# A change to a kernel

A Trainium2 kernel in Tile for eight cores. Each change is traced through the code before it is run; then its result is given, and at the end why.

## The inputs

From the reference program:

~~~python
kernel_name = 'mk_seq_postln_d1_jaxref_r4_454550'
~~~

The reference program's inputs, by name, type and shape, before any split over the cores:

~~~text
L0_attn_x: bfloat16 [8, 1024, 256]
L0_attn_W_in: bfloat16 [256, 1024]
L0_attn_W_conv: bfloat16 [512, 3]
L0_attn_W_x: bfloat16 [512, 48]
L0_attn_W_dt: bfloat16 [16, 512]
L0_attn_b_dt: bfloat16 [512]
L0_attn_A_log: bfloat16 [512, 16]
L0_attn_D_param: bfloat16 [512]
L0_attn_W_out: bfloat16 [512, 256]
L0_ffn_router_w: bfloat16 [8, 256]
L0_ffn_wg: bfloat16 [8, 256, 1024]
L0_ffn_wu: bfloat16 [8, 256, 1024]
L0_ffn_wd: bfloat16 [8, 1024, 256]
~~~

## The kernel

This version passes the check below.

~~~python
import concourse.bass as bass
import concourse.tile as tile
from concourse import mybir
from concourse.kernels.custom_comms.operand import get_peer_info
from concourse.libnrt import ArmIdentity
F32 = mybir.dt.float32
F16 = mybir.dt.float16
BF16 = mybir.dt.bfloat16
I32 = mybir.dt.int32
U32 = mybir.dt.uint32
ALU = mybir.AluOpType
ACTF = mybir.ActivationFunctionType
AX = mybir.AxisListType
PSUM = bass.MemoryType.PSUM
DRAM = bass.MemoryType.DRAM
L = 1024
NT = 8
D = 256
DI = 512
NB = 4
NS = 16
NE = 8
FF = 1024
CAP = 1280
NBLK = CAP // 128
NC = 8
NTOK = NC * L
GROUPS = [list(range(8))]
ROOT = {ArmIdentity(k, n=128).logical: ArmIdentity(k, n=128).pa for k in range(128)}
CORES = ("core_a", "core_b", "hbm")
def input_shard_spec():
    return {
        "L0_attn_x": (CORES, None, None),
        "L0_ffn_wg": (CORES, None, None),
        "L0_ffn_wu": (CORES, None, None),
        "L0_ffn_wd": (CORES, None, None),
    }
def _after(tc, later, earlier):
    tc.add_manual_dep(later.ins, earlier.ins.name,
                      mybir.DependencyInfo(mybir.DependencyClass.Sync, mybir.DependencyReason.DATA), reason="order")
def kernel(tc, ins, outs):
    nc = tc.nc
    out = outs[0]
    x_in = ins["L0_attn_x"]
    V, S, G, T = nc.vector, nc.scalar, nc.gpsimd, nc.tensor
    with tc.tile_pool(name="const", bufs=1) as cp, tc.tile_pool(name="dram", bufs=1, space=DRAM) as dp:
        id16 = cp.tile([128, 128], F16, name="id16")
        idb = cp.tile([128, 128], BF16, name="idb")
        tri = cp.tile([128, 128], F16, name="tri")
        ones16 = cp.tile([128, 128], F16, name="ones16")
        iota_l = cp.tile([128, 128], F16, name="iota_l")
        iota_e = cp.tile([128, NE], F32, name="iota_e")
        tokid = cp.tile([128, NC * NT, 1], F16, name="tokid")
        pidf = cp.tile([128, 1], F32, name="pidf")
        koff = cp.tile([128, 7], F32, name="koff")
        koffs = cp.tile([128, 7, 7], F32, name="koffs")
        thr0 = cp.tile([128, 1], F32, name="thr0")
        exb = cp.tile([128, 2 * NC * NT + 1], F32, name="exb")
        onesf = cp.tile([128, 2 * NC * NT], F32, name="onesf")
        thi = cp.tile([128, NBLK], F16, name="thi")
        xb = cp.tile([128, NT, D], BF16, name="xb")
        yg = cp.tile([128, NB, L], F16, name="yg")
        wout = cp.tile([128, NB, D], F16, name="wout")
        rwT = cp.tile([128, 2, NE], F16, name="rwT")
        wg = cp.tile([128, 2, FF], BF16, name="wg")
        wu = cp.tile([128, 2, FF], BF16, name="wu")
        wd = cp.tile([128, 8, D], BF16, name="wd")
        epsc = cp.tile([128, 1], F32, name="epsc")
        xall = dp.tile([NTOK, D], F16, name="xall")
        eall = dp.tile([NE * CAP, D], F16, name="eall")
        crow = dp.tile([NS, L], F16, name="crow")
        ET = mybir.EngineType
        with tc.tile_pool(name="post", bufs=1) as qp:
            st = qp.tile([128, NT, 6], F32, name="st")
            mv = qp.tile([128, NT, 2], F32, name="mv")
            rstd = qp.tile([128, NT], F32, name="rstd")
            nmr = qp.tile([128, NT], F32, name="nmr")
            tw = qp.tile([128, NT, 2], F32, name="tw")
            ixf = qp.tile([128, NT, 2], F32, name="ixf")
            keys = qp.tile([128, NC, NT], F32, name="keys")
            key = qp.tile([128, NE, NT], F32, name="key")
            oh = qp.tile([128, 2, NT, NE], F32, name="oh")
            x1 = qp.tile([128, NT, D], F16, name="x1")
            with tc.tile_pool(name="s6", bufs=1) as sp, tc.tile_pool(name="sc", bufs=3) as wp, \
                    tc.tile_pool(name="s6ps", bufs=1, space=PSUM) as ps, \
                    tc.manual_schedule(engines={ET.PE, ET.Activation, ET.DVE, ET.Pool}):
                delta = sp.tile([128, NB, L], F32, name="delta")
                u16 = sp.tile([128, NB, L], F16, name="u16")
                duT = [sp.tile([128, NT, 128], F16, name=f"duT{b}") for b in range(NB)]
                cbc = [sp.tile([128, 4, L], F16, name=f"cbc{q}") for q in range(3)]
                diag = [sp.tile([128, NT, 128], F16, name=f"diag{n}") for n in range(NS)]
                ddiag = sp.tile([128, NB, 128], F16, name="ddiag")
                aneg = sp.tile([128, NB, NS], F32, name="aneg")
                bs = sp.tile([128, NT, NS], F32, name="bs")
                bs16 = sp.tile([128, NT, NS], F16, name="bs16")
                cs = sp.tile([128, NT, NS], F32, name="cs")
                cdiag = {n: sp.tile([128, NT, 128], F16, name=f"cdiag{n}") for n in (3, 12)}
                xdh = sp.tile([48, L], F16, name="xdh")
                wdth = sp.tile([16, DI], F16, name="wdth")
                vf = sp.tile([128, 2, NB], F32, name="vf")
                wob = sp.tile([128, NB, D], BF16, name="wob")
                rwb = sp.tile([NE, D], BF16, name="rwb")
                rwh = sp.tile([NE, D], F16, name="rwh")
                alog = sp.tile([128, NB, NS], BF16, name="alog")
                vecs = sp.tile([128, 2, NB], BF16, name="vecs")
                wdt = sp.tile([16, DI], BF16, name="wdt")
                win = sp.tile([128, 2, 2 * DI], BF16, name="win")
                xTb = sp.tile([128, 2, L], BF16, name="xTb")
                def psum_full(tag, name):
                    return ps.tile([128, L], F32, name=name, tag=tag, bufs=2 if tag == "mm" else 1)
                def mm_res(b, tag):
                    pr = psum_full(tag, "pr")
                    for hf in range(2):
                        for k in range(2):
                            T.matmul(pr[:, hf * 512:(hf + 1) * 512], win[:, k, DI + b * 128:DI + (b + 1) * 128],
                                     xTb[:, k, hf * 512:(hf + 1) * 512], start=(k == 0), stop=(k == 1))
                    return pr
                def mm_delta(b, tag):
                    pd = psum_full(tag, "pd")
                    for hf in range(2):
                        T.matmul(pd[:, hf * 512:(hf + 1) * 512], wdth[:, b * 128:(b + 1) * 128], xdh[0:16, hf * 512:(hf + 1) * 512], start=True, stop=True)
                    return pd
                with tc.tile_pool(name="pre", bufs=1) as rp:
                    wz = rp.tile([128, 512], F16, name="wz")
                    wcb = rp.tile([128, DI // 2, 3], BF16, name="wcb")
                    wcp = rp.tile([128, 2, 3], BF16, name="wcp")
                    wcf = rp.tile([128, 2, 3], F32, name="wcf")
                    wx = rp.tile([128, NB, 48], BF16, name="wx")
                    wxh = rp.tile([128, NB, 48], F16, name="wxh")
                    blob = sp.tile([128, 4 * L], F16, name="blob", tag="c3")
                    wj = blob[:, 0:3 * DI].rearrange("p (k j c) -> p k j c", k=2, j=3)
                    xTh = blob[:, 3 * DI:3 * DI + 2 * (L + 2)].rearrange("p (k l) -> p k l", k=2)
                    wconv = ins["L0_attn_W_conv"]
                    nc.scalar.dma_start(alog[:], ins["L0_attn_A_log"].rearrange("(k p) n -> p k n", p=128))
                    for hf in range(2):
                        nc.sync.dma_start(xb[:, hf * 4:hf * 4 + 4], x_in[0, hf * 512:(hf + 1) * 512, :].rearrange("(t p) d -> p t d", p=128))
                    nc.sync.dma_start(win[:], ins["L0_attn_W_in"].rearrange("(k p) d -> p k d", p=128))
                    nc.sync.dma_start(wcb[:], wconv[DI // 2:, :].rearrange("d j -> (d j)")[None, :].broadcast_to([128, 3 * DI // 2]).rearrange("p (d j) -> p d j", j=3))
                    nc.sync.dma_start(wcp[:], wconv[0:DI // 2, :].rearrange("(k p) j -> p k j", p=128))
                    nc.sync.dma_start(wx[:], ins["L0_attn_W_x"].rearrange("(k p) c -> p k c", p=128))
                    nc.sync.dma_start(wdt[:], ins["L0_attn_W_dt"][:, :])
                    nc.sync.dma_start(vecs[:, 0], ins["L0_attn_b_dt"].rearrange("(k p) -> p k", p=128), allow_slow_non_contiguous=True)
                    nc.sync.dma_start(vecs[:, 1], ins["L0_attn_D_param"].rearrange("(k p) -> p k", p=128), allow_slow_non_contiguous=True)
                    nc.sync.dma_start(wob[:], ins["L0_attn_W_out"].rearrange("(k p) d -> p k d", p=128))
                    nc.sync.dma_start(rwb[:], ins["L0_ffn_router_w"][:, :])
                    S.activation(aneg[:], alog[:], ACTF.Exp)
                    S.preload_act_table_set("silu_and_others")
                    V.memset(ones16[:], 1.0)
                    V.memset(wz[:], 0.0)
                    G.affine_select(id16[:], ones16[:], pattern=[[-1, 128]], compare_op=ALU.is_equal, fill=0.0, base=0, channel_multiplier=1)
                    V.tensor_copy(idb[:], id16[:])
                    V.memset(epsc[:], 1e-5)
                    V.tensor_scalar(aneg[:], aneg[:], -1.0, None, ALU.mult)
                    V.memset(xTh[:, :, 0:2], 0.0)
                    warm = psum_full("mm", "warm")
                    for i in range(10):
                        T.matmul(warm[:, 0:512], ones16[:], wz[:], start=True, stop=True)
                    ptx = [ps.tile([128, 2, 512], BF16, name="ptx", tag="py", bufs=2) for _ in range(2)]
                    for hf in range(2):
                        for k in range(2):
                            for t in range(hf * 4, hf * 4 + 4):
                                T.transpose(ptx[hf][:, k, (t % 4) * 128:(t % 4 + 1) * 128], xb[:, t, k * 128:(k + 1) * 128], idb[:])
                        V.tensor_copy(xTb[:, :, hf * 512:(hf + 1) * 512], ptx[hf][:])
                        S.copy(xTh[:, :, 2 + hf * 512: 2 + (hf + 1) * 512], ptx[hf][:])
                    for k in range(2):
                        for j in range(3):
                            (G if k else V).tensor_tensor(wj[:, k, j], win[:, k, DI // 2:DI], wcb[:, :, j], ALU.mult)
                    V.tensor_copy(wcf[:], wcp[:])
                    V.tensor_copy(wxh[:], wx[:])
                    V.tensor_copy(wdth[:], wdt[:])
                    V.tensor_copy(vf[:], vecs[:])
                    G.affine_select(tri[:], ones16[:], pattern=[[1, 128]], compare_op=ALU.is_gt, fill=0.0, base=0, channel_multiplier=-1)
                    G.iota(iota_l[:], pattern=[[1, 128]], base=0, channel_multiplier=0, allow_small_or_imprecise_dtypes=True)
                    G.iota(iota_e[:], pattern=[[1, NE]], base=0, channel_multiplier=0, allow_small_or_imprecise_dtypes=True)
                    G.iota(tokid[:, :, 0], pattern=[[1, NC * NT]], base=0, channel_multiplier=0, allow_small_or_imprecise_dtypes=True)
                    G.iota(pidf[:], pattern=[[0, 1]], base=0, channel_multiplier=1, allow_small_or_imprecise_dtypes=True)
                    G.iota(koff[:], pattern=[[1, 7]], base=1, channel_multiplier=0, allow_small_or_imprecise_dtypes=True)
                    for it in range(7):
                        G.tensor_scalar(koffs[:, it], koff[:], 0.125 / 8 ** it, None, ALU.mult)
                    G.memset(thr0[:], 0.0)
                    G.memset(exb[:, 0:1], 1.0)
                    G.memset(onesf[:], 1.0)
                    G.iota(thi[:], pattern=[[1, NBLK]], base=1, channel_multiplier=0, allow_small_or_imprecise_dtypes=True)
                    for bb in range(NB):
                        G.tensor_scalar(ddiag[:, bb], id16[:], vf[:, 1, bb:bb + 1], None, ALU.mult)
                    praw = []
                    for b, tg in ((0, "mm"), (1, "aux")):
                        p = psum_full(tg, "praw")
                        for hf in range(2):
                            for k in range(2):
                                T.matmul(p[:, hf * 512:(hf + 1) * 512], win[:, k, b * 128:(b + 1) * 128],
                                         xTb[:, k, hf * 512:(hf + 1) * 512], start=(k == 0), stop=(k == 1))
                        praw.append(p)
                    def conv_half(pu, b, hf):
                        i = 0
                        for j in range(3):
                            for k in range(2):
                                T.matmul(pu, wj[:, k, j, (b - 2) * 128:(b - 1) * 128],
                                         xTh[:, k, hf * 512 + j: hf * 512 + j + 512], start=(i == 0), stop=(i == 5))
                                i += 1
                    pc2 = psum_full("mm", "pc2")
                    pc3 = [ps.tile([128, 512], F32, name="pc3", tag="py", bufs=2) for _ in range(2)]
                    for hf in range(2):
                        conv_half(pc2[:, hf * 512:(hf + 1) * 512], 2, hf)
                    for hf in range(2):
                        conv_half(pc3[hf][:], 3, hf)
                    acc = []
                    for b in range(2):
                        a_ = wp.tile([128, L], F32, name="cacc", tag="dA", bufs=6)
                        S.activation(a_[:], praw[b][:], ACTF.Copy, scale=wcf[:, b, 2:3])
                        acc.append(a_)
                    for b in range(2):
                        a_ = acc[b]
                        V.scalar_tensor_tensor(a_[:, 1:], praw[b][:, 0:L - 1], wcf[:, b, 1:2], a_[:, 1:], ALU.mult, ALU.add)
                        for c0, c1 in ((2, L),) if b == 0 else ((2, 512), (512, L)):
                            V.scalar_tensor_tensor(a_[:, c0:c1], praw[b][:, c0 - 2:c1 - 2], wcf[:, b, 0:1], a_[:, c0:c1], ALU.mult, ALU.add)
                    S.activation(u16[:, 0], acc[0][:], ACTF.Silu)
                    S.activation(u16[:, 2], pc2[:], ACTF.Silu)
                    for hf in range(2):
                        S.activation(u16[:, 3, hf * 512:(hf + 1) * 512], pc3[hf][:], ACTF.Silu)
                    for hf in range(2):
                        S.activation(u16[:, 1, hf * 512:(hf + 1) * 512], acc[1][:, hf * 512:(hf + 1) * 512], ACTF.Silu)
                    xd = [ps.tile([48, 512], F32, name="xd", tag="mm", bufs=2) for _ in range(2)]
                    for b in (0, 2, 3, 1):
                        for hf in range(2):
                            T.matmul(xd[hf][:], wxh[:, b], u16[:, b, hf * 512:(hf + 1) * 512], start=(b == 0), stop=(b == 1))
                    V.tensor_copy(xdh[:, 0:512], xd[0][:])
                    S.preload_act_table_set("softplus")
                    S.copy(xdh[:, 512:], xd[1][:])
                    nc.sync.dma_start(crow[:], xdh[32:48, :])
                    cbc.append(sp.tile([128, 4, L], F16, name="cbc3", tag="c3"))
                    for q in range(4):
                        nc.sync.dma_start(cbc[q][:], crow[q * 4:(q + 1) * 4, :][None].broadcast_to([128, 4, L]))
                    pd0 = mm_delta(0, "mm")
                    pbt = ps.tile([128, NT, 48], F16, name="pbt", tag="mm", bufs=2)
                    for t in range(NT):
                        T.transpose(pbt[:, t], xdh[:, t * 128:(t + 1) * 128], id16[0:48, 0:48])
                    wrm0 = psum_full("aux", "wrm0")
                    for i in range(5):
                        T.matmul(wrm0[:, 0:512], ones16[:], u16[:, 0, 0:512], start=True, stop=True)
                    for hf in range(2):
                        S.activation(delta[:, 0, hf * 512:(hf + 1) * 512], pd0[:, hf * 512:(hf + 1) * 512], ACTF.Softplus, bias=vf[:, 0, 0:1])
                    V.tensor_copy(bs16[:], pbt[:, :, 16:32])
                    V.tensor_copy(bs[:], bs16[:])
                    V.tensor_copy(cs[:], pbt[:, :, 32:48])
                def diag_dve(n):
                    V.tensor_tensor(diag[n][:], id16[:, None, :].broadcast_to([128, NT, 128]), bs16[:, :, n:n + 1].broadcast_to([128, NT, 128]), ALU.mult)
                def diag_pool(n, dst=None, src=bs):
                    G.affine_select((dst or diag[n])[:], src[:, :, n:n + 1].broadcast_to([128, NT, 128]), pattern=[[0, NT], [-1, 128]],
                                    compare_op=ALU.is_equal, fill=0.0, base=0, channel_multiplier=1)
                def du_part(b, du, hs):
                    V.tensor_tensor(du[:, hs], delta[:, b, hs], u16[:, b, hs], ALU.mult)
                def du_transposes(b, du, pt, ts):
                    for t in ts:
                        T.transpose(pt[:, t * 128:(t + 1) * 128], du[:, t * 128:(t + 1) * 128], id16[:])
                H0, H1 = slice(0, 512), slice(512, L)
                dAs, hs_, prs, pbs, pys = {}, {}, {}, {}, {}
                def exp_step(i):
                    b, n = divmod(i, NS)
                    dAs[i] = wp.tile([128, L], F32, name="dA", tag="dA", bufs=6)
                    S.activation(dAs[i][:], delta[:, b], ACTF.Exp, scale=aneg[:, b, n:n + 1])
                def dbu_step(i):
                    b, n = divmod(i, NS)
                    pbs[i] = psum_full("mm", "pbu")
                    for t in range(NT):
                        T.matmul(pbs[i][:, t * 128:(t + 1) * 128], duT[b][:, t], diag[n][:, t], start=True, stop=True)
                def y_step(i):
                    b, n = divmod(i, NS)
                    if n == 0:
                        pys[b] = [ps.tile([128, 512], F32, name="py", tag="py", bufs=2) for _ in range(2)]
                    for hf in range(2):
                        hs = slice(hf * 512, (hf + 1) * 512)
                        if n == 0:
                            T.matmul(pys[b][hf][:], ddiag[:, b], u16[:, b, hs], start=True, stop=False)
                        if i in TY:
                            for t in range(hf * 4, hf * 4 + 4):
                                T.matmul(pys[b][hf][:, (t % 4) * 128:(t % 4 + 1) * 128], prs[i][:, t * 128:(t + 1) * 128], cdiag[n][:, t], start=False, stop=False)
                        else:
                            T.matmul(pys[b][hf][:], id16[:], prs[i][:, hs], start=False, stop=(n == NS - 1))
                def gate(b, hf):
                    hs = slice(hf * 512, (hf + 1) * 512)
                    V.tensor_tensor(yg[:, b, hs], pys[b][hf][:], yg[:, b, hs], ALU.mult)
                def ty_step(i):
                    pt = ps.tile([128, L], F16, name="pth", tag="aux")
                    for t in range(NT):
                        T.transpose(pt[:, t * 128:(t + 1) * 128], hs_[i][:, t * 128:(t + 1) * 128], id16[:])
                    prs[i] = wp.tile([128, L], F16, name="hT", tag="prd", bufs=YLAG + 1)
                    S.copy(prs[i][:], pt[:])
                def diag_act(n):
                    for t in range(NT):
                        S.activation(diag[n][:, t], id16[:], ACTF.Copy, scale=bs[:, t, n:n + 1])
                for n in range(0, 6):
                    diag_pool(n)
                du0 = wp.tile([128, L], F16, name="du", tag="h", bufs=7)
                pt0 = [ps.tile([128, 512], F16, name="ptd0", tag="py", bufs=2) for _ in range(2)]
                for hs in (H0, H1):
                    du_part(0, du0, hs)
                for q, hs in enumerate((H0, H1)):
                    for t in range(4):
                        T.transpose(pt0[q][:, t * 128:(t + 1) * 128], du0[:, (q * 4 + t) * 128:(q * 4 + t + 1) * 128], id16[:])
                    V.tensor_copy(duT[0][:, q * 4:q * 4 + 4], pt0[q][:].rearrange("p (t d) -> p t d", t=4))
                dbu_step(0)
                dbu_step(1)
                pr0 = mm_res(0, "aux")
                pd1 = [ps.tile([128, 512], F32, name="pd1", tag="py", bufs=2) for _ in range(2)]
                for hf in range(2):
                    T.matmul(pd1[hf][:], wdth[:, 128:256], xdh[0:16, hf * 512:(hf + 1) * 512], start=True, stop=True)
                ELEAD = 5
                for i in range(ELEAD):
                    exp_step(i)
                POOL_DIAG = {0: 6, 1: 7, 3: 8, 4: 9, 5: 10, 7: 11, 8: 12}
                ACT_DIAG = {6: 14, 8: 13, 9: 15}
                CDIAG_AT = {12: 12, 15: 3}
                TY = {12, 19, 28, 35, 44, 51}
                DU_AT = {7: 1, 25: 2, 41: 3}
                DU_PE = {8: 1, 30: 2, 46: 3}
                YLAG = 4
                NU = NB * NS
                dus = {}
                group = {}
                for i in range(NU):
                    b, n = divmod(i, NS)
                    grp = 0 < b < NB - 1 and n == 9
                    if i % NS == YLAG and i > NS:
                        yb = wp.tile([128, L], F16, name="yb", tag="h", bufs=7)
                        for hf in range(2):
                            S.copy(yb[:, hf * 512:(hf + 1) * 512], pys[i // NS - 1][hf][:])
                    if i + ELEAD < NU and not (grp or i == 2 or i == 3):
                        exp_step(i + ELEAD)
                    if 0 < i < NU - 1:
                        dbu_step(i + 1)
                    if i == 1:
                        for hf in range(2):
                            S.activation(delta[:, 1, hf * 512:(hf + 1) * 512], pd1[hf][:], ACTF.Softplus, bias=vf[:, 0, 1:2])
                        S.activation(yg[:, 0], pr0[:], ACTF.Silu)
                    if i == 3:
                        for hf in range(2):
                            hs = slice(hf * 512, (hf + 1) * 512)
                            pr1 = ps.tile([128, 512], F32, name="pr1", tag="py", bufs=2)
                            for k in range(2):
                                T.matmul(pr1[:], win[:, k, DI + 128:DI + 256], xTb[:, k, hs], start=(k == 0), stop=(k == 1))
                            S.activation(yg[:, 1, hs], pr1[:], ACTF.Silu)
                        exp_step(i + ELEAD - 1)
                        exp_step(i + ELEAD)
                    if 0 < b < NB - 1 and n == 8:
                        pd = mm_delta(b + 1, "aux")
                        S.activation(delta[:, b + 1], pd[:], ACTF.Softplus, bias=vf[:, 0, b + 1:b + 2])
                    if grp:
                        pr = mm_res(b + 1, "aux")
                        S.activation(yg[:, b + 1], pr[:], ACTF.Silu)
                        exp_step(i + ELEAD)
                    if i in ACT_DIAG:
                        diag_act(ACT_DIAG[i])
                    h = hs_[i] = wp.tile([128, L], F16, name="h", tag="h", bufs=7)
                    scan = V.tensor_tensor_scan(h[:], dAs[i][:], pbs[i][:], 0.0, ALU.mult, ALU.add)
                    if i in POOL_DIAG:
                        diag_pool(POOL_DIAG[i])
                    if i in CDIAG_AT:
                        diag_pool(CDIAG_AT[i], cdiag[CDIAG_AT[i]], cs)
                    if i in DU_AT:
                        b = DU_AT[i]
                        dus[b] = wp.tile([128, L], F16, name="du", tag="h", bufs=7)
                        (V if b == 1 else G).tensor_tensor(dus[b][:], delta[:, b], u16[:, b], ALU.mult)
                    if i - 1 in TY:
                        ty_step(i - 1)
                    if i in DU_PE:
                        b = DU_PE[i]
                        pt = ps.tile([128, L], F16, name="ptd", tag="aux")
                        du_transposes(b, dus[b], pt, range(NT))
                        S.copy(duT[b][:], pt[:].rearrange("p (t d) -> p t d", t=NT))
                    if i % NS == YLAG + 1 and i > NS:
                        G.tensor_tensor(yg[:, i // NS - 1], yb[:], yg[:, i // NS - 1], ALU.mult)
                    if i in TY:
                        prs[i] = None
                    else:
                        prs[i] = wp.tile([128, L], F16, name="prd", tag="prd", bufs=YLAG + 1)
                    n = i % NS
                    if i in TY:
                        pass
                    elif i < NU - 1:
                        G.tensor_tensor(prs[i][:], h[:], cbc[n // 4][:, n % 4], ALU.mult)
                    else:
                        for hs in (H0, H1):
                            V.tensor_tensor(prs[i][:, hs], h[:, hs], cbc[n // 4][:, n % 4, hs], ALU.mult)
                    if i >= YLAG:
                        y_step(i - YLAG)
                    if i == NU - 1:
                        y_step(NU - 4)
                        y_step(NU - 3)
                    if i == 8:
                        for w_, nm, pat in ((wg, "L0_ffn_wg", "(k p) f -> p k f"), (wu, "L0_ffn_wu", "(k p) f -> p k f"), (wd, "L0_ffn_wd", "(k p) d -> p k d")):
                            _after(tc, nc.sync.dma_start(w_[:], ins[nm][0].rearrange(pat, p=128)), scan)
                    if i == 21:
                        S.copy(wout[:], wob[:])
                        S.copy(rwh[:], rwb[:])
                        prw = ps.tile([128, 2, NE], F16, name="prw", tag="aux")
                        for k in range(2):
                            T.transpose(prw[:, k], rwh[:, k * 128:(k + 1) * 128], id16[0:NE, 0:NE])
                        S.copy(rwT[:], prw[:])
                    if i == 59 or i == 63:
                        z = ps.tile([128, 4, D], F32, name="pz", tag="aux" if i == 59 else "mm", bufs=1 if i == 59 else 2)
                        for j in range(4):
                            t = (0 if i == 59 else 4) + j
                            T.matmul(z[:, j], idb[:], xb[:, t], start=(j % 2 == 0), stop=False)
                            for b in range(NB - 1):
                                T.matmul(z[:, j], yg[:, b, t * 128:(t + 1) * 128], wout[:, b], start=False, stop=False)
                        if i == 59:
                            z0 = z
                        else:
                            z1 = z
                S.preload_act_table_set("natural_log_exp_and_others")
                y_step(NU - 2)
                y_step(NU - 1)
                ptx1 = [ps.tile([128, 2, 512], F16, name="ptx1", tag="py", bufs=2) for _ in range(2)]
                x1T = wp.tile([128, 2, L], F16, name="x1T", tag="dA", bufs=6)
                pl = ps.tile([128, NT, NE], F32, name="pl", tag="mm", bufs=2)
                mx = wp.tile([128, NT, 8], F32, name="mx", tag="mx", bufs=1)
                ix = wp.tile([128, NT, 8], U32, name="ix", tag="ix", bufs=1)
                negm = wp.tile([128, NT], F32, name="negm", tag="negm", bufs=1)
                zs = (z0, z1)
                for g in range(2):
                    gate(NB - 1, g)
                    for j in range(4):
                        t = g * 4 + j
                        T.matmul(zs[g][:, j], yg[:, NB - 1, t * 128:(t + 1) * 128], wout[:, NB - 1], start=False, stop=(j % 2 == 1))
                def ln_stats(g):
                    for t in range(g * 4, g * 4 + 4):
                        V.bn_stats(st[:, t], zs[g][:, t % 4])
                    for t in range(g * 4, g * 4 + 4):
                        V.bn_aggr(mv[:, t], st[:, t])
                def ln_rstd(g):
                    gs = slice(g * 4, g * 4 + 4)
                    S.activation(rstd[:, gs], mv[:, gs, 1], ACTF.Ln, bias=epsc[:])
                    S.activation(rstd[:, gs], rstd[:, gs], ACTF.Exp, scale=-0.5)
                ln_stats(0)
                ln_stats(1)
                ln_rstd(0)
                G.tensor_scalar(negm[:, 0:4], mv[:, 0:4, 0], -1.0, None, ALU.mult)
                G.tensor_tensor(nmr[:, 0:4], negm[:, 0:4], rstd[:, 0:4], ALU.mult)
                for t in range(4):
                    S.activation(x1[:, t], zs[0][:, t], ACTF.Identity, scale=rstd[:, t:t + 1], bias=nmr[:, t:t + 1])
                    if t == 1:
                        ln_rstd(1)
                for t in range(4, 8):
                    V.tensor_scalar(x1[:, t], zs[1][:, t - 4], mv[:, t, 0:1], rstd[:, t:t + 1], ALU.subtract, ALU.mult)
                for g in range(2):
                    for j in range(4):
                        t = g * 4 + j
                        for k in range(2):
                            T.transpose(ptx1[g][:, k, j * 128:(j + 1) * 128], x1[:, t, k * 128:(k + 1) * 128], id16[:])
                    (V.tensor_copy if g else S.copy)(x1T[:, :, g * 512:(g + 1) * 512], ptx1[g][:])
                    for j in range(4):
                        t = g * 4 + j
                        for k in range(2):
                            T.matmul(pl[:, t], x1T[:, k, t * 128:(t + 1) * 128], rwT[:, k], start=(k == 0), stop=(k == 1))
                for t in range(NT):
                    V.max(mx[:, t], pl[:, t])
                for t in range(NT):
                    V.max_index(ix[:, t], mx[:, t], pl[:, t])
                ex = wp.tile([128, NT, 8], F32, name="ex", tag="ex", bufs=1)
                sm = wp.tile([128, NT], F32, name="sm", tag="sm", bufs=1)
                den = wp.tile([128, NT], F32, name="den", tag="den", bufs=1)
                fw = wp.tile([128, 2, NT, NE], F32, name="fw", tag="fw", bufs=1)
                V.tensor_tensor(ex[:], mx[:], mx[:, :, 0:1].broadcast_to([128, NT, 8]), ALU.subtract)
                S.activation(ex[:], ex[:], ACTF.Exp)
                V.tensor_copy(ixf[:], ix[:, :, 0:2])
                for k in range(2):
                    V.tensor_tensor(oh[:, k], iota_e[:, None, :].broadcast_to([128, NT, NE]), ixf[:, :, k:k + 1].broadcast_to([128, NT, NE]), ALU.is_equal)
                V.tensor_reduce(sm[:], ex[:], AX.X, ALU.add)
                V.scalar_tensor_tensor(den[:], sm[:], 1e-6, ex[:, :, 1], ALU.mult, ALU.add)
                V.tensor_scalar(den[:], den[:], 1.0, None, ALU.add)
                V.reciprocal(tw[:, :, 0], den[:])
                V.scalar_tensor_tensor(tw[:, :, 1], ex[:, :, 1], 1e-30, tw[:, :, 0], ALU.max, ALU.mult)
                for k in range(2):
                    V.tensor_tensor(fw[:, k], oh[:, k], tw[:, :, k:k + 1].broadcast_to([128, NT, NE]), ALU.mult)
                V.tensor_tensor(key[:].rearrange("p e t -> p t e"), fw[:, 0], fw[:, 1], ALU.add)
            with tc.tile_pool(name="post2", bufs=1) as q2:
                with tc.tile_pool(name="rps", bufs=1, space=PSUM) as ps:
                    with tc.collective(replica_groups=GROUPS, shared_outs=[keys[:], xall[:]], sems=2) as cc:
                        s0, s1 = cc.sems
                        i0 = cc.remote_dma_broadcast_einops(keys[:], key[:], remote_sem=s0, rearrange="R p S t -> S p R t")
                        cc.wait_inc(s0, i0, acquire=[keys[:]])
                        i1 = cc.remote_dma_broadcast_einops(xall[:].rearrange("(r t p) d -> r t p d", r=NC, t=NT), x1[:], remote_sem=s1, repeat="R p t d -> S R t p d")
                        cc.wait_inc(s1, i1, acquire=[xall[:]])
                    NCOL = NC * NT
                    NIT = 7
                    kf = keys[:].rearrange("p r t -> p (r t)")
                    cb = q2.tile([128, 7], F32, name="cb", tag="cb", bufs=2)
                    cand = koffs[:, 0]
                    thr = thr0
                    step = 0.125
                    for it in range(NIT):
                        ge = q2.tile([128, 7, NCOL], F16, name="ge", tag="ge", bufs=2)
                        V.tensor_tensor(ge[:], kf[:, None, :].broadcast_to([128, 7, NCOL]), cand[:, :, None].broadcast_to([128, 7, NCOL]), ALU.is_ge)
                        pc = ps.tile([128, 7, 8], F32, name="pc", tag="pc", bufs=2)
                        gev = ge[:].rearrange("p c (j i) -> p c j i", j=8)
                        for j in range(8):
                            T.matmul(pc[:], ones16[:], gev[:, :, j], start=(j == 0), stop=(j == 7))
                        if it + 1 < NIT:
                            cb = q2.tile([128, 7], F32, name="cb", tag="cb", bufs=2)
                            V.tensor_scalar(cb[:], koffs[:, it + 1], thr[:], None, ALU.add)
                        cnt = q2.tile([128, 7], F32, name="cnt", tag="cnt", bufs=2)
                        V.tensor_reduce(cnt[:], pc[:], AX.X, ALU.add)
                        gef = q2.tile([128, 7], F32, name="gef", tag="gef", bufs=2)
                        num = q2.tile([128, 1], F32, name="num", tag="num", bufs=2)
                        V.tensor_scalar(gef[:], cnt[:], float(CAP) - 0.5, 0.0, ALU.is_gt, ALU.add, accum_out=num[:])
                        if it + 1 < NIT:
                            ncand = q2.tile([128, 7], F32, name="ncand", tag="ncand", bufs=2)
                            V.scalar_tensor_tensor(ncand[:], num[:].broadcast_to([128, 7]), step, cb[:], ALU.mult, ALU.add)
                            cand = ncand[:]
                        nthr = q2.tile([128, 1], F32, name="nthr", tag="nthr", bufs=2)
                        V.scalar_tensor_tensor(nthr[:], num[:], step, thr[:], ALU.mult, ALU.add)
                        thr = nthr
                        if it + 1 < NIT:
                            step = step / 8
                    hit = q2.tile([128, 1], F32, name="hit")
                    lot = q2.tile([128, 1], F32, name="lot")
                    V.tensor_scalar(hit[:], thr[:], step, None, ALU.add)
                    V.tensor_scalar(lot[:], thr[:], 1e-35, None, ALU.max)
                    src = q2.tile([128, 2, NCOL], F16, name="src")
                    V.tensor_scalar(src[:, 0], kf, hit[:], None, ALU.is_ge)
                    V.scalar_tensor_tensor(src[:, 1], kf, lot[:], src[:, 0], ALU.is_ge, ALU.subtract)
                    pp = ps.tile([128, 2, 2 * NCOL], F32, name="pp", tag="pp", bufs=1)
                    srcf = src[:].rearrange("p k c -> p (k c)")
                    T.matmul(pp[:, 1], ones16[:], srcf, start=True, stop=True)
                    T.matmul(pp[:, 0], tri[:], srcf, start=True, stop=True)
                    V.tensor_tensor_scan(exb[:, 1:], onesf[:], pp[:, 1], 1.0, ALU.mult, ALU.add)
                    pos2 = q2.tile([128, 2, NCOL], F32, name="pos2")
                    posp = q2.tile([128, NCOL], F32, name="posp")
                    qi = q2.tile([128, 3, NCOL], I32, name="qi")
                    qh = q2.tile([128, 2, NCOL], F16, name="qh")
                    neg = q2.tile([128, 16], F32, name="neg")
                    poso = q2.tile([128, NE, NT], F32, name="poso")
                    olo = q2.tile([128, NCOL, 128], F16, name="olo")
                    hoh = q2.tile([128, 2, NCOL, NBLK], F16, name="hoh")
                    hd = q2.tile([128, NCOL, NBLK], F16, name="hd")
                    kept = q2.tile([128, NCOL], F32, name="kept")
                    posx = q2.tile([128, NCOL], F32, name="posx")
                    wrm = ps.tile([128, 512], F32, name="wrm", tag="wrm", bufs=1)
                    pix = ps.tile([128, 2, NBLK], F32, name="pix", tag="pix", bufs=1)
                    def lo_bcast(c0):
                        return iota_l[:, None, :].broadcast_to([128, 8, 128]), qh[:, 1, c0:c0 + 8, None].broadcast_to([128, 8, 128])
                    with tc.manual_schedule(engines={ET.DVE, ET.Activation, ET.PE}):
                        V.tensor_tensor(pos2[:].rearrange("p k c -> p (k c)"), exb[:, 0:2 * NCOL], pp[:, 0], ALU.add)
                        V.tensor_tensor(pos2[:], pos2[:], src[:], ALU.mult)
                        V.scalar_tensor_tensor(qi[:, 0], pos2[:, 0], 127.0, pos2[:, 1], ALU.add, ALU.add)
                        V.tensor_scalar(qi[:, 2], qi[:, 0], 127, None, ALU.bitwise_and)
                        V.tensor_scalar(qi[:, 1], qi[:, 0], 7, None, ALU.logical_shift_right)
                        V.tensor_copy(qh[:], qi[:, 1:3])
                        V.tensor_scalar(neg[:], qi[:, 2, 48:64], -1.0, None, ALU.mult)
                        G.tensor_tensor(olo[:, 32:40], *lo_bcast(32), ALU.subtract)
                        V.tensor_tensor(hd[:], qh[:, 0, :, None].broadcast_to([128, NCOL, NBLK]), thi[:, None, :].broadcast_to([128, NCOL, NBLK]), ALU.is_equal)
                        G.tensor_tensor(hoh[:, 0], hd[:], tokid[:, :, 0:1].broadcast_to([128, NCOL, NBLK]), ALU.mult)
                        G.tensor_tensor(olo[:, 40:48], *lo_bcast(40), ALU.subtract)
                        for c in range(48, 64):
                            S.activation(olo[:, c], iota_l[:], ACTF.Identity, bias=neg[:, c - 48:c - 47])
                            if c == 51:
                                S.activation(hoh[:, 1], hd[:], ACTF.Copy, scale=pidf[:])
                        S.preload_act_table_set("silu_and_others")
                        blocks = (0, 8, 16, 32, 48, 24, 56, 40)
                        for c0 in blocks:
                            if c0 < 32:
                                V.tensor_tensor(olo[:, c0:c0 + 8], *lo_bcast(c0), ALU.is_equal)
                            else:
                                V.tensor_scalar(olo[:, c0:c0 + 8], olo[:, c0:c0 + 8], 0.0, None, ALU.is_equal)
                            if c0 == 8:
                                V.tensor_tensor(posp[:], pos2[:, 0], pos2[:, 1], ALU.add)
                                V.tensor_tensor(kept[:], src[:, 0], src[:, 1], ALU.add)
                                V.scalar_tensor_tensor(posx[:], kept[:], -4096.0, posp[:], ALU.mult, ALU.add)
                            for c in range(c0, c0 + 8):
                                T.matmul(pix[:], olo[:, c], hoh[:, :, c], start=(c == 0), stop=(c == 47))
                        for i in range(8):
                            T.matmul(wrm[:], ones16[:], olo[:, 40:44].rearrange("p c l -> p (c l)"), start=True, stop=True)
                    gidx = q2.tile([128, NBLK], U32, name="gidx")
                    gf = q2.tile([128, NBLK], F32, name="gf")
                    V.tensor_copy(gf[:], pix[:, 1])
                    V.scalar_tensor_tensor(gidx[:], pix[:, 0], 128.0, gf[:], ALU.mult, ALU.add)
                    with tc.collective(replica_groups=GROUPS, shared_outs=[poso[:]], sems=1) as cc:
                        (s0,) = cc.sems
                        i0 = cc.remote_dma_broadcast_einops(poso[:], posx[:].rearrange("p (r t) -> p r t", r=NC), remote_sem=s0, rearrange="R p S t -> S p R t")
                        cc.wait_inc(s0, i0, acquire=[poso[:]])
                wsel = q2.tile([128, NT, 2], F32, name="wsel")
                cidx = q2.tile([128, 2, NT], U32, name="cidx")
                tmp = q2.tile([128, NT, NE], F32, name="tmp")
                sl = q2.tile([128, NT], F32, name="sl")
                for k in range(2):
                    V.tensor_tensor(tmp[:], oh[:, k], poso[:].rearrange("p e t -> p t e"), ALU.mult)
                    V.tensor_reduce(sl[:], tmp[:], AX.X, ALU.add)
                    V.scalar_tensor_tensor(wsel[:, :, k], sl[:], float(CAP - 4096), tw[:, :, k], ALU.is_le, ALU.mult)
                    V.tensor_scalar(sl[:], sl[:], 4095.0, float(CAP - 1), ALU.add, ALU.min)
                    V.scalar_tensor_tensor(cidx[:, k], ixf[:, :, k], float(CAP), sl[:], ALU.mult, ALU.add)
                outt = q2.tile([128, NT, D], BF16, name="outt")
                CHUNKS = [(0, 1), (1, 2), (3, 2), (5, 2), (7, 2), (9, 1)]
                with tc.tile_pool(name="ew", bufs=2) as wp:
                    with tc.tile_pool(name="eps", bufs=1, space=PSUM) as ps, \
                            tc.collective(replica_groups=GROUPS, shared_outs=[eall[:]], sems=len(CHUNKS)) as cc:
                        state = {}
                        def load_chunk(c):
                            b0, nb = CHUNKS[c]
                            xg = wp.tile([128, 2, D], F16, name="xg", tag="xg", bufs=3)
                            xgT = wp.tile([128, 2, 256], BF16, name="xgT", tag="xgT", bufs=2)
                            pt = ps.tile([128, 2, 256], F16, name="ptg", tag="ptg", bufs=2)
                            for j in range(nb):
                                G.indirect_dma_start(xg[:, j], None, xall[:, :], bass.IndirectOffsetOnAxis(gidx[:, b0 + j:b0 + j + 1], 0))
                                for k in range(2):
                                    T.transpose(pt[:, k, j * 128:(j + 1) * 128], xg[:, j, k * 128:(k + 1) * 128], id16[:])
                            V.tensor_copy(xgT[:, :, 0:nb * 128], pt[:, :, 0:nb * 128])
                            state[c] = xgT, wp.tile([128, 8, nb * 128], BF16, name="hT", tag=f"hT{nb}", bufs=2)
                        def gate_up(c, f0):
                            W = CHUNKS[c][1] * 128
                            FB = 512 // W
                            xgT, hT = state[c]
                            pgg = ps.tile([128, FB, W], F32, name="pgg", tag="pgg", bufs=2)
                            puu = ps.tile([128, FB, W], F32, name="puu", tag="puu", bufs=2)
                            for f in range(FB):
                                ft = f0 + f
                                for w_, p_ in ((wg, pgg), (wu, puu)):
                                    for k in range(2):
                                        T.matmul(p_[:, f], w_[:, k, ft * 128:(ft + 1) * 128], xgT[:, k, 0:W], start=(k == 0), stop=(k == 1))
                            sg = wp.tile([128, FB, W], BF16, name="sg", tag="sg", bufs=2)
                            S.activation(sg[:], pgg[:], ACTF.Silu)
                            V.tensor_tensor(hT[:, f0:f0 + FB], sg[:], puu[:], ALU.mult)
                        def down(c):
                            b0, nb = CHUNKS[c]
                            hT = state[c][1]
                            pe = ps.tile([128, 2, D], F32, name="pe", tag="pe", bufs=2)
                            for j in range(nb):
                                for ft in range(8):
                                    T.matmul(pe[:, j], hT[:, ft, j * 128:(j + 1) * 128], wd[:, ft], start=(ft == 0), stop=(ft == 7))
                            eo = wp.tile([128, 2, D], F16, name="eo", tag="eo", bufs=3)
                            S.copy(eo[:, 0:nb], pe[:, 0:nb])
                            ev = eall[:].rearrange("(r b p) d -> r b p d", r=NE, b=NBLK)[:, b0:b0 + nb]
                            i0 = cc.remote_dma_broadcast_einops(ev, eo[:, 0:nb], remote_sem=cc.sems[c], repeat="R p b d -> S R b p d", exact_deps=True)
                            cc.wait_inc(cc.sems[c], i0, acquire=[eall[:]])
                        with tc.manual_schedule(engines={ET.PE, ET.Activation}):
                            load_chunk(0)
                            for c, (b0, nb) in enumerate(CHUNKS):
                                fs = list(range(0, 8, 4 // nb))
                                for f0 in fs[:len(fs) // 2]:
                                    gate_up(c, f0)
                                if c > 0:
                                    down(c - 1)
                                if c + 1 < len(CHUNKS):
                                    load_chunk(c + 1)
                                for f0 in fs[len(fs) // 2:]:
                                    gate_up(c, f0)
                            down(len(CHUNKS) - 1)
                with tc.tile_pool(name="fin", bufs=1) as fp, tc.tile_pool(name="fw_", bufs=4) as wp:
                    every = [fp.tile([128, NC, D], BF16, name=f"every{t}") for t in range(NT)]
                    gas = {}
                    LAG = 3
                    def gather(t):
                        ga = gas[t] = fp.tile([128, 2, D], F16, name=f"ga{t}")
                        for k in range(2):
                            G.indirect_dma_start(ga[:, k], None, eall[:, :], bass.IndirectOffsetOnAxis(cidx[:, k, t:t + 1], 0))
                    def finish(t):
                        z = wp.tile([128, D], F32, name="z", tag="z")
                        V.scalar_tensor_tensor(z[:], gas[t][:, 0], wsel[:, t, 0:1], x1[:, t], ALU.mult, ALU.add)
                        V.scalar_tensor_tensor(z[:], gas[t][:, 1], wsel[:, t, 1:2], z[:], ALU.mult, ALU.add)
                        V.bn_stats(st[:, t], z[:])
                        V.bn_aggr(mv[:, t], st[:, t])
                        S.activation(rstd[:, t:t + 1], mv[:, t, 1:2], ACTF.Ln, bias=epsc[:])
                        S.activation(rstd[:, t:t + 1], rstd[:, t:t + 1], ACTF.Exp, scale=-0.5)
                        V.tensor_scalar(outt[:, t], z[:], mv[:, t, 0:1], rstd[:, t:t + 1], ALU.subtract, ALU.mult)
                    tc.keep_in_program_order(S.preload_act_table_set("natural_log_exp_and_others"))
                    with tc.collective(replica_groups=GROUPS, shared_outs=[e[:] for e in every], sems=NT) as cc:
                        for t in range(LAG):
                            gather(t)
                        for t in range(NT):
                            if t + LAG < NT:
                                gather(t + LAG)
                            finish(t)
                            rows = slice(t * 128, (t + 1) * 128)
                            for arm in tc.SwitchCoreId([ET.Pool, ET.SP], n=128):
                                r = arm.logical % NC
                                if r:
                                    root = ROOT[arm.logical - r]
                                    peer = get_peer_info(arm.pa, root)
                                    cc.remote_dma(every[t][:, r], outt[:, t], remote_sem=cc.sems[t], pid=peer.peer_pid,
                                                  routing_id=peer.peer_routing_id, dma_engine_mask=peer.peer_dma_mask)
                                else:
                                    if t == 0:
                                        cc.wait_entry_barrier(synchronizes=[])
                                    inc = sum(get_peer_info(ROOT[arm.logical + q], arm.pa).peer_dma_mask.bit_count() for q in range(1, NC))
                                    cc.wait_inc(cc.sems[t], inc, acquire=[every[t][:, 1:]])
                                    nc.sync.dma_start(out[0, rows], outt[:, t])
                                    nc.sync.dma_start(out[1:, rows, :].rearrange("r p d -> p r d"), every[t][:, 1:])
~~~

## The check

Each version is built for the chip and then run in the instruction-level simulator with its race detector on. The run must end, and the outputs must be finite and agree with the reference within bounds. A version can fail by a data race, a semaphore race, a deadlock, NaN or inf, wrong values, a read of memory that it has not written, or a refusal by the build. The simulator fills memory that was never written with NaN and refuses most reads of bytes that still belong to an earlier tile. Tile gives a tile its slot at its first write; tiles of one tag take their slots in the order in which the code first writes them, while other ready work may be reordered; a deadlock over slots is found when the kernel is built.

## Change 1, to the kernel above

~~~diff
--- before.py
+++ after.py
@@ -308,8 +308,8 @@
                 ELEAD = 5
                 for i in range(ELEAD):
                     exp_step(i)
-                POOL_DIAG = {0: 6, 1: 7, 3: 8, 4: 9, 5: 10, 7: 11, 8: 12}
-                ACT_DIAG = {6: 14, 8: 13, 9: 15}
+                POOL_DIAG = {0: 6, 1: 7, 3: 8, 4: 9, 5: 10, 7: 11}
+                ACT_DIAG = {7: 12, 8: 13, 10: 14, 12: 15}
                 CDIAG_AT = {12: 12, 15: 3}
                 TY = {12, 19, 28, 35, 44, 51}
                 DU_AT = {7: 1, 25: 2, 41: 3}
@@ -382,6 +382,17 @@
                     else:
                         for hs in (H0, H1):
                             V.tensor_tensor(prs[i][:, hs], h[:, hs], cbc[n // 4][:, n % 4, hs], ALU.mult)
+                    if i == 59 or i == 63:
+                        z = ps.tile([128, 4, D], F32, name="pz", tag="aux" if i == 59 else "mm", bufs=1 if i == 59 else 2)
+                        for j in range(4):
+                            t = (0 if i == 59 else 4) + j
+                            T.matmul(z[:, j], idb[:], xb[:, t], start=(j % 2 == 0), stop=False)
+                            for b in range(NB - 1):
+                                T.matmul(z[:, j], yg[:, b, t * 128:(t + 1) * 128], wout[:, b], start=False, stop=False)
+                        if i == 59:
+                            z0 = z
+                        else:
+                            z1 = z
                     if i >= YLAG:
                         y_step(i - YLAG)
                     if i == NU - 1:
@@ -397,23 +408,13 @@
                         for k in range(2):
                             T.transpose(prw[:, k], rwh[:, k * 128:(k + 1) * 128], id16[0:NE, 0:NE])
                         S.copy(rwT[:], prw[:])
-                    if i == 59 or i == 63:
-                        z = ps.tile([128, 4, D], F32, name="pz", tag="aux" if i == 59 else "mm", bufs=1 if i == 59 else 2)
-                        for j in range(4):
-                            t = (0 if i == 59 else 4) + j
-                            T.matmul(z[:, j], idb[:], xb[:, t], start=(j % 2 == 0), stop=False)
-                            for b in range(NB - 1):
-                                T.matmul(z[:, j], yg[:, b, t * 128:(t + 1) * 128], wout[:, b], start=False, stop=False)
-                        if i == 59:
-                            z0 = z
-                        else:
-                            z1 = z
                 S.preload_act_table_set("natural_log_exp_and_others")
                 y_step(NU - 2)
                 y_step(NU - 1)
                 ptx1 = [ps.tile([128, 2, 512], F16, name="ptx1", tag="py", bufs=2) for _ in range(2)]
                 x1T = wp.tile([128, 2, L], F16, name="x1T", tag="dA", bufs=6)
-                pl = ps.tile([128, NT, NE], F32, name="pl", tag="mm", bufs=2)
+                plf = psum_full("mm", "pl")
+                pl = plf[:, 0:NT * NE].rearrange("p (t e) -> p t e", e=NE)
                 mx = wp.tile([128, NT, 8], F32, name="mx", tag="mx", bufs=1)
                 ix = wp.tile([128, NT, 8], U32, name="ix", tag="ix", bufs=1)
                 negm = wp.tile([128, NT], F32, name="negm", tag="negm", bufs=1)
@@ -432,17 +433,24 @@
                     gs = slice(g * 4, g * 4 + 4)
                     S.activation(rstd[:, gs], mv[:, gs, 1], ACTF.Ln, bias=epsc[:])
                     S.activation(rstd[:, gs], rstd[:, gs], ACTF.Exp, scale=-0.5)
+                for i in range(10):
+                    T.matmul(plf[:, 512:], ones16[:], diag[0][:, 0:4].rearrange("p t l -> p (t l)"), start=True, stop=True)
                 ln_stats(0)
                 ln_stats(1)
                 ln_rstd(0)
                 G.tensor_scalar(negm[:, 0:4], mv[:, 0:4, 0], -1.0, None, ALU.mult)
                 G.tensor_tensor(nmr[:, 0:4], negm[:, 0:4], rstd[:, 0:4], ALU.mult)
-                for t in range(4):
-                    S.activation(x1[:, t], zs[0][:, t], ACTF.Identity, scale=rstd[:, t:t + 1], bias=nmr[:, t:t + 1])
-                    if t == 1:
-                        ln_rstd(1)
-                for t in range(4, 8):
-                    V.tensor_scalar(x1[:, t], zs[1][:, t - 4], mv[:, t, 0:1], rstd[:, t:t + 1], ALU.subtract, ALU.mult)
+                G.tensor_scalar(negm[:, 7:8], mv[:, 7:8, 0], -1.0, None, ALU.mult)
+                G.tensor_tensor(nmr[:, 7:8], negm[:, 7:8], rstd[:, 7:8], ALU.mult)
+                def apply_act(t):
+                    S.activation(x1[:, t], zs[t // 4][:, t % 4], ACTF.Identity, scale=rstd[:, t:t + 1], bias=nmr[:, t:t + 1])
+                apply_act(0)
+                apply_act(1)
+                ln_rstd(1)
+                apply_act(2)
+                apply_act(7)
+                for t in range(3, 7):
+                    V.tensor_scalar(x1[:, t], zs[t // 4][:, t % 4], mv[:, t, 0:1], rstd[:, t:t + 1], ALU.subtract, ALU.mult)
                 for g in range(2):
                     for j in range(4):
                         t = g * 4 + j
~~~

### Trace

1. Hunks in order.
- Tables: `POOL_DIAG` loses `8: 12`; `ACT_DIAG` becomes `{7: 12, 8: 13, 10: 14, 12: 15}`. Touches `diag[12..15]`.
- The `pz` block moves from after the i == 21 block to before `y_step(i - YLAG)`. Touches PSUM tags "aux" and "mm".
- `pl` becomes a view of `plf`, a [128, 1024] F32 tile of tag "mm".
- Ten matmuls are added into `plf[:, 512:]`, reading `diag[0]`.
- Two Pool instructions are added on column 7 of `negm` and `nmr`. The apply loops are re-split: ACT takes t = 0, 1, 2, 7, DVE takes 3 to 6, and `ln_rstd(1)` sits after `apply_act(1)`.

2. Are all diagonals written before use? `dbu_step(i + 1)` at trip i reads `diag[(i + 1) % 16]`. Index 12 is first read at i = 11 and written at i = 7. Index 13 is read at i = 12 and written at i = 8. Index 14 is read at i = 13 and written at i = 10. Index 15 is read at i = 14 and written at i = 12. Pool still covers 6 to 11 by i = 7: 6 at i = 0 (read at i = 5), 11 at i = 7 (read at i = 10). `diag_act` takes `scale=bs[:, t, n:n + 1]`, an F32 [128,1] operand, and `bs` is written once before the loop. Every index has a writer ahead of its reader.

3. Does the earlier `pz` find its slot and operands? At i = 59 the tag is "aux", bufs=1. Its last preceding tile is `pth`, from `ty_step(51)` at i = 52, read by `S.copy(prs[i][:], pt[:])`. It is complete without anything later in program order. `yg[:, 0..2]` is needed: the Pool multiply for block 2 runs at i = 53 (53 % 16 == 5, 53 // 16 - 1 = 2). `wout` is copied at i = 21. All three blocks are ready.

4. At i = 63 the tag is "mm", bufs=2, held by `pbs[62]` and `pbs[63]`. The new tile takes the slot of `pbs[62]`, whose last reader is scan 62. `dbu_step` does not run at i = 63. The matmuls of `pz` therefore wait only on DVE work already issued. `y_step(59)`, `y_step(60)` and `y_step(61)` follow on PE; they wait on `prs`, whose Pool or DVE multiplies do not wait on `z`. No cycle forms.

5. Does the z accumulation survive the move? Each bank holds two t columns, 256 × 4 = 1 KiB each. `start=(j % 2 == 0)` clears the bank's bits once; j odd then overwrites its clear columns. The Trainium skill says on its PSUM page that a matmul without `first_mm` overwrites where the bit is clear and adds where it is set. Banks of `py` are other tiles, so the intervening `y_step` matmuls do not clear them.

6. `plf` is [128, 1024] F32, 4 KiB, equal to the largest of the other "mm" tiles, so the tag does not grow. It takes the slot of `pbs[63]`, read by scan 63. `pl` is `plf[:, 0:64]`, 256 bytes in the first bank; `plf[:, 512:]` is exactly the second bank. The warming matmuls use `start=True` and clear only the second bank, so the logits are safe. Operands: `ones16` F16 and `diag[0][:, 0:4]`, 4 × 128 = 512 F16 columns, written before the loop and still in the open `sp` pool. One bank wide, legal. Nothing reads the second bank.

7. Are same-bank reads by ACT and DVE a collision? t = 2 (ACT) and t = 3 (DVE) share the second bank of `z0`; t = 7 (ACT) and t = 6 (DVE) share the second bank of `z1`. The dependency tracker serializes any same-bank pair of two engines within one tensor. Order follows the trace: `apply_act(2)` and `apply_act(7)` come before the DVE loop, and neither waits on it. This closes.

8. Next the column-7 instructions. Does each read have a writer? The first is `G.tensor_scalar(negm[:, 7:8], mv[:, 7:8, 0], -1.0, None, ALU.mult)`. `mv[:, 7]` is written by `ln_stats(1)`, range 4 to 7, called above it. That read is ordered.

9. The second is `G.tensor_tensor(nmr[:, 7:8], negm[:, 7:8], rstd[:, 7:8], ALU.mult)`. Who writes `rstd[:, 7]`? `ln_rstd(g)` writes `gs = slice(g * 4, g * 4 + 4)`. `ln_rstd(0)`, called above, writes columns 0 to 3. Column 7 belongs to `ln_rstd(1)`, which writes 4 to 7, and that call stands after `apply_act(0)` and `apply_act(1)`, below the Pool read.

10. Could an earlier write or a reordering save it? `rstd` is a tile of pool "post", bufs=1; before this point no line writes it besides `ln_rstd(0)`. The later writer in `finish(t)` comes much later. Dependencies come from traced accesses, so the Pool read becomes an earlier accessor, and the `Ln` write to `rstd[:, 4:8]` must wait for that read, a write-after-read. Pool and Activation are both under `tc.manual_schedule`, so their queues keep code order. The read therefore precedes the write on every schedule.

11. What is in those bytes? Pools "const" and "post" are open from the start of the kernel and no SBUF pool preceded "post" at that address. The bytes were never written, hence NaN in the simulator. `nmr[:, 7]` becomes NaN, `apply_act(7)` takes it as `bias=nmr[:, 7:8]`, and `x1[:, 7]` would be NaN on all partitions, spreading to router logits, the gathers and the output.

12. The old code had no such read: Pool handled only columns 0 to 3, after `ln_rstd(0)`, and t = 4 to 7 went through DVE after `ln_rstd(1)`. In the new DVE loop, t = 4, 5, 6 read `rstd` after `ln_rstd(1)`, and t = 3 after `ln_rstd(0)`; these are sound.

13. Weighing: table edits, the moved `pz` block and the `plf` view all close. The single fault is the Pool read of `rstd[:, 7:8]` ahead of its first writer, certain on every schedule. Its first manifestation is a read of never-written memory; if the simulator lets the read pass, the same fault surfaces as NaN in `nmr`. The forecast is a failure at that read, with NaN as the nearest alternative label.

Verdict before the run: it reads memory that it has not written, or goes out of bounds (chance of passing: 3 in 100).

### Result

The version read memory that it had not written, or went out of bounds.

~~~text
concourse.bass_interp.WorkerFailure: Worker process crashed during simulation: 1 (exit code 1), 2 (exit code 1), 3 (exit code 1), 4 (exit code 1), 5 (exit code 1), 6 (exit code 1), 7 (exit code 1), 8 (exit code 1)
Worker 1 raised RuntimeError: Attempt to read data for sbuf tensor rstd_129 (id: 30) accessed memory that's uninitialized
(The other workers' errors are in this exception's `raised`, and on stderr.)
~~~

## Trying a fix

Steps 9 to 11 found this fault. The message's `rstd_129`, "uninitialized", is tile `rstd`: the added `nmr[:, 7:8]` multiply reads `rstd[:, 7:8]` above `ln_rstd(1)`, its first writer. The repair moves that line below the call and above `apply_act(7)`, which needs it.

~~~diff
--- before.py
+++ after.py
@@ -442,5 +442,4 @@
                 G.tensor_tensor(nmr[:, 0:4], negm[:, 0:4], rstd[:, 0:4], ALU.mult)
                 G.tensor_scalar(negm[:, 7:8], mv[:, 7:8, 0], -1.0, None, ALU.mult)
-                G.tensor_tensor(nmr[:, 7:8], negm[:, 7:8], rstd[:, 7:8], ALU.mult)
                 def apply_act(t):
                     S.activation(x1[:, t], zs[t // 4][:, t % 4], ACTF.Identity, scale=rstd[:, t:t + 1], bias=nmr[:, t:t + 1])
@@ -448,4 +447,5 @@
                 apply_act(1)
                 ln_rstd(1)
+                G.tensor_tensor(nmr[:, 7:8], negm[:, 7:8], rstd[:, 7:8], ALU.mult)
                 apply_act(2)
                 apply_act(7)
~~~

The multiply now follows both writers of its operands, and `apply_act(7)` follows the multiply. Pool waits on Activation's `ln_rstd(1)`, which waits on no later Pool work, so no cycle arises and no space is added. The remaining risk is a second fault hidden by the first, in the moved `pz` block or the `plf` view; their slots and banks close on recount, so a pass is likely. Chance of passing: 92 in 100.

The patched version passed the check.

The pass confirms the cure: the `nmr[:, 7:8]` multiply now follows `ln_rstd(1)`, with no order beyond what its operands need. The re-split stays whole and nothing is given up. Moving both column-7 Pool lines there would serve too. The pass shows no hidden fault in the simulator (the patched version was not run on a chip). It does not test the moved `pz` block or the `plf` view alone.

## Why change 1 failed

The rule comes from the code and the stated check: dependencies follow the traced accesses, so a read takes what earlier code wrote, and a later write waits for that read. Before the change, Pool read only columns that `ln_rstd(0)` had written, and the rest went through DVE below `ln_rstd(1)`.

A chip would be harmed: the order is in the program, so `nmr[:, 7]` would be formed from leftover SBUF bytes and `x1[:, 7]` would get a wrong bias (not run).

The trace in hindsight. The forecast was right. Steps 9 and 10 decided it, and step 13's order, the refused read ahead of NaN, is what the run showed.

Step 11's spread to the router and output was not run, since the simulator stopped at the read.

To carry over. When a read is added or moved, check for each part of the tile that it reads which line or call writes that part, and that this writer stands above the read; a write to other columns of the same tile does not serve.
